# A change to a kernel

A Trainium2 kernel in raw Bass. Each change is traced through the code before it is run; then its result is given, and at the end why.

## The inputs

From the reference program:

~~~python
kernel_name = 'mk_dlrm_tower_d1_rec_r8_17b2c2'
~~~

The reference program's inputs, by name, type and shape:

~~~text
dense_ctx: float32 [2048, 16]
ids: int32 [2048, 32]
tbl_0: float32 [1000, 64]
tbl_1: float32 [125000, 64]
tbl_2: float32 [12500, 64]
tbl_3: float32 [1250, 64]
tbl_4: float32 [12500, 64]
tbl_5: float32 [125000, 64]
tbl_6: float32 [1000, 64]
tbl_7: float32 [12500, 64]
tbl_8: float32 [125000, 64]
tbl_9: float32 [1000, 64]
tbl_10: float32 [1000, 64]
tbl_11: float32 [1250, 64]
tbl_12: float32 [12500, 64]
tbl_13: float32 [12500, 64]
tbl_14: float32 [1250, 64]
tbl_15: float32 [1000, 64]
tbl_16: float32 [1250, 64]
tbl_17: float32 [12500, 64]
tbl_18: float32 [1250, 64]
tbl_19: float32 [12500, 64]
tbl_20: float32 [1000, 64]
tbl_21: float32 [1000, 64]
tbl_22: float32 [1000, 64]
tbl_23: float32 [12500, 64]
tbl_24: float32 [1250, 64]
tbl_25: float32 [1250, 64]
tbl_26: float32 [1250, 64]
tbl_27: float32 [1000, 64]
tbl_28: float32 [1250, 64]
tbl_29: float32 [1000, 64]
tbl_30: float32 [1000, 64]
tbl_31: float32 [1000, 64]
W_top1: float32 [512, 512]
b_top1: float32 [512]
W_top2: float32 [512, 256]
b_top2: float32 [256]
W_top3: float32 [256, 1]
L0_rec_kernel: float32 [64, 496, 64]
~~~

## The kernel

This version passes the check below.

~~~python
from contextlib import ExitStack
import concourse.bass as bass
from concourse import mybir
ALU = mybir.AluOpType
ACT = mybir.ActivationFunctionType
AX_X = mybir.AxisListType.X
F32 = mybir.dt.float32
F32R = mybir.dt.float32r
I32 = mybir.dt.int32
U32 = mybir.dt.uint32
P = 128
BANK = 512
QF = 4
SLOT = 16
QUAD_LEADS = (1, 1, 1, 1, 1, 1, 1, 1)
MLP_LEADS = (1, 1, 1, 1, 1, 1, 1, 1, 1)
LOW_AFTER = (1, 2, 3, 5)
WITHIN_AT = {7: 0, 18: 2, 26: 4, 31: 6, 32: 6}
T_RING = 3
SHARED_RING = 3
SUMMED_RING = 2
ACT_PAIRS = 8
K_LEAD, K_STEP = 10, 2
K_AHEAD = 3
MLP_SLOTS = ((0, 5), (0, 10), (0, 16), (0, 22), (0, 29), (1, 5), (1, 10), (1, 16), (1, 22))
GATHER_FROM, GATHER_STEP = 0.5, 0.85
FOLD = 8
KRING = 5
def plan(fields):
    quads = fields // QF
    kinds = [(i, j) for i in range(quads) for j in range(i + 1, quads)]
    for s, i in WITHIN_AT.items():
        kinds.insert(s, (i, None))
    slots, n = [], 0
    for i, j in kinds:
        if j is None:
            quad = [QF * i, QF * i + QF]
            crossing = [(q + a, q + b) for q in quad for a in (0, 1) for b in (2, 3)]
            beside = [(q + a, q + a + 1) for q in quad for a in (0, 2)]
            last = [s for s, x in WITHIN_AT.items() if x == i]
            pairs = crossing + beside if len(last) == 1 else crossing if len(slots) == last[0] else beside
        else:
            pairs = [(QF * i + a, QF * j + b) for a in range(QF) for b in range(QF)]
        slots.append((n, pairs, i, j))
        n += len(pairs)
    assert n == fields * (fields - 1) // 2 and len(slots) % T_RING == 0
    return slots
def runs(pairs):
    out = []
    for m, (i, _) in enumerate(pairs):
        if out and out[-1][0] == i:
            out[-1][2] += 1
        else:
            out.append([i, m, 1])
    return out
def dlrm_tower(nc, dense, ids, tables, W1, b1, W2, b2, W3, KT, out):
    B, DC = dense.shape
    NF = len(tables)
    D = tables[0].shape[1]
    H1, H2 = W2.shape
    TILES = B // P
    BODIES = TILES // 2
    NP = NF * (NF - 1) // 2
    QUADS = NF // QF
    KC = W1.shape[0] // P
    M1, M2 = H1 // P, H2 // P
    PB = 2 * P
    SLOTS = plan(NF)
    NS = len(SLOTS)
    assert NP + DC == KC * P and M1 == KC and D == P // 2 and TILES % 2 == 0
    uses = [[s for s, (_, pairs, _, _) in enumerate(SLOTS) if any(i // QF == q for i, _ in pairs)] for q in range(QUADS)]
    first_use, last_use = [min(x) for x in uses], [max(x) for x in uses]
    ERING = 4
    TR_AT = {1: (0, 2), 3: (0, 3), 8: (0, 4), 14: (0, 5), 20: (0, 6), 24: (0, 7), 27: (1, 0), 31: (1, 1)}
    CAST_AT = {3: (0, 4), 8: (0, 5), 14: (0, 6), 18: (0, 7), 21: (1, 0), 24: (1, 1), 28: (1, 2), 31: (1, 3)}
    START_CAST_AT = {0: 2, 2: 3}
    for s, (ahead, q) in TR_AT.items():
        before = q + QUADS * ahead - ERING
        assert before < 0 or s >= last_use[before]
        assert s < first_use[q] + NS * ahead
    GATHERS_AT = {}
    for q in range(QUADS):
        at = min(s for s, (_, _, i, j) in enumerate(SLOTS) if q in ((i, i + 1) if j is None else (j,)))
        GATHERS_AT.setdefault(at, []).append(q)
    WHOLE = [4, 12, 20]
    HALVED = [0, 8, 16, 24, 28, 30]
    SUMMED = sorted(WHOLE + HALVED)
    SHARED = [s for s in range(NS) if s not in SUMMED]
    assert all(len(SLOTS[s][1]) == SLOT for s in SUMMED)
    assert 2 * len(SUMMED) % SUMMED_RING == 0 and 2 * len(SHARED) % SHARED_RING == 0
    STEPS = D // FOLD
    def place(u, s):
        if s in SHARED:
            return (len(SHARED) * u + SHARED.index(s)) % SHARED_RING
        return SHARED_RING + (len(SUMMED) * u + SUMMED.index(s)) % SUMMED_RING
    def by_slot(items):
        at = {}
        for s, *item in items:
            at.setdefault(s % NS, []).append((s // NS, *item))
        return at
    SUM_AT = by_slot([(k + 3, k) for k in SUMMED])
    FOLD_AT = by_slot([(k + 4, k) for k in SUMMED])
    REDUCE_AT = by_slot([(k + 1 + (k + 1 in SUMMED), k) for k in SHARED])
    PAST = 1 + max(s for at in (SUM_AT, FOLD_AT, REDUCE_AT) for s in at if any(x[0] for x in at[s]))
    MLP = [("z", 1)] + [("layer1", m) for m in range(M1)] + [("layer2", m) for m in range(M2)] + [("layer3", 0), ("z", 0)]
    BATCHES = len(MLP)
    MLP_AT = {at: batch for batch, at in enumerate(MLP_SLOTS)}
    assert len(MLP_AT) == BATCHES and not any(s in TR_AT or s in SUM_AT for _, s in MLP_AT)
    QUAD_EVAC_AT = {(s - lead) % NS: (x[0] - (s < lead), x[1]) for (s, x), lead in zip(TR_AT.items(), QUAD_LEADS)}
    MLP_EVAC_AT = {(u, s - lead): batch for ((u, s), batch), lead in zip(MLP_AT.items(), MLP_LEADS)}
    def quads_before(s):
        return sum(x <= s for x in TR_AT)
    def batches_before(u, s):
        return sum(at < (u, s) for at in MLP_AT)
    ctx = ExitStack()
    with ctx:
        def sb(name, shape, dt):
            return ctx.enter_context(nc.sbuf_tensor(name, shape, dt))
        def sem(name):
            return ctx.enter_context(nc.semaphore(name))
        kst = sb("kst", [P, NP * D], F32R)
        E = sb("E", [P, 2, NF, D], F32)
        nat = sb("nat", [P, 2, QF, 2, D], F32R)
        eA = sb("eA", [P, ERING, QF, P], F32R)
        eB = sb("eB", [P, ERING, QF, P], F32R)
        prod = sb("prod", [P, SHARED_RING + SUMMED_RING, SLOT * D], F32)
        z = sb("z", [P, 2, KC * P], F32)
        mlp = sb("mlp", [P, (KC + M1 + M2) * PB + KC * H1 + M1 * H2], F32)
        mlp_at = 0
        def part(blocks, width):
            nonlocal mlp_at
            mlp_at += blocks * width
            return mlp[:, mlp_at - blocks * width:mlp_at].rearrange("p (k c) -> p k c", k=blocks)
        zT, h1T, h2T, w1, w2 = part(KC, PB), part(M1, PB), part(M2, PB), part(KC, H1), part(M1, H2)
        raw = [mlp[0:D, r * SLOT * D:(r + 1) * SLOT * D] for r in range(KRING)]
        w3 = sb("w3", [P, M2], F32)
        b1c = sb("b1c", [P, M1], F32)
        b2c = sb("b2c", [P, M2], F32)
        identr = sb("identr", [P, P], F32R)
        ident = identr[:, :].bitcast(F32)
        ident_start = z[:, 0, 0:P]
        idx = sb("idx", [P, 2, NF], I32)
        y = sb("y", [1, PB], F32)
        T = ctx.enter_context(nc.psum_tensor("T", [P, T_RING, SLOT * D], F32))
        psE = psM = ctx.enter_context(nc.psum_tensor("psE", [P, BANK], F32))
        psZ = ctx.enter_context(nc.psum_tensor("psZ", [P, SLOT, FOLD], F32))
        idx_in = [sem(f"idx_in{u}") for u in range(2)]
        gathered = [[sem(f"gathered{u}_{q}") for q in range(QUADS)] for u in range(2)]
        dense_in = [sem(f"dense_in{u}") for u in range(2)]
        weights_in = sem("weights_in")
        k_in = [sem(f"k_in{r}") for r in range(KRING)]
        kh_done = sem("kh_done")
        k_done = sem("k_done")
        ident_0 = sem("ident_0")
        ident_1 = sem("ident_1")
        identr_done = sem("identr_done")
        cast_done = sem("cast_done")
        low_done = sem("low_done")
        e_transposed = sem("e_transposed")
        a_done = sem("a_done")
        b_done = [sem(f"b_done{r}") for r in range(ERING)]
        t_ready = sem("t_ready")
        mult_done = sem("mult_done")
        dve_reduced = sem("dve_reduced")
        act_reduced = sem("act_reduced")
        summed = sem("summed")
        folded = sem("folded")
        halved = sem("halved")
        mlp_pe = sem("mlp_pe")
        mlp_act = sem("mlp_act")
        y_out = sem("y_out")
        def share(size):
            return size - ACT_PAIRS * size // SLOT
        def k_cols(s):
            return slice(SLOTS[s][0] * D, (SLOTS[s][0] + len(SLOTS[s][1])) * D)
        def k_before(s, lead):
            upto = [min(NS, lead + K_STEP * x) for x in (s - 1, s)]
            return range(upto[0] if s else 0, upto[1])
        def bodies(eng, body):
            body(0, True, False)
            with eng.Fori(1, BODIES - 1) as b:
                body(b, False, False)
            body(BODIES - 1, False, True)
        def ordinal(b, batch):
            return (b - 1) * BATCHES + 1 + batch
        END = ordinal(BODIES, 0)
        def free_bank(i):
            return T[:, i // 2, i % 2 * BANK:(i % 2 + 1) * BANK]
        def z_read(b, u):
            return ordinal(b, BATCHES - 1) + 1 if u == 0 else ordinal(b + 1, 0) + 1
        block = ctx.enter_context(nc.Block())
        @block.sync
        def _(sp):
            def load_k(c):
                if c >= KRING:
                    sp.wait_ge(k_done, c - KRING + 1)
                sp.dma_start(raw[c % KRING][:, 0:len(SLOTS[c][1]) * D], KT[:, k_cols(c)]).then_inc(k_in[c % KRING], 16)
            def load_idx(t, u):
                sp.dma_start(idx[:, u, :], ids[bass.ts(t, P), :]).then_inc(idx_in[u], 16)
            def load_dense(t, u):
                sp.dma_start(z[:, u, NP:NP + DC], dense[bass.ts(t, P), :]).then_inc(dense_in[u], 16)
            def swap_halves(Q, r):
                sp.wait_ge(a_done, Q + 1)
                sp.dma_start(eB[0:D, r].bitcast(F32), eA[D:P, r].bitcast(F32)).then_inc(b_done[r], 16)
                sp.dma_start(eB[D:P, r].bitcast(F32), eA[0:D, r].bitcast(F32)).then_inc(b_done[r], 16)
            def store_y(b, more=0):
                sp.wait_ge(mlp_act, ordinal(b, BATCHES - 2) + 1 + more)
                sp.dma_start(out[:, bass.ts(b - 1, PB)], y[:, :]).then_inc(y_out, 16)
            load_idx(0, 0)
            for c in range(KRING):
                load_k(c)
            load_idx(1, 1)
            for c in range(KRING, K_LEAD):
                load_k(c)
            swap_halves(0, 0)
            def body(b, first, last):
                for u in range(2):
                    t = 2 * b + u
                    for s in range(NS):
                        if first and u == 0:
                            for c in k_before(s, K_LEAD + KRING):
                                if c >= K_LEAD:
                                    load_k(c)
                            if s == 0:
                                swap_halves(1, 1)
                            if s == 2:
                                load_dense(0, 0)
                                load_dense(1, 1)
                            if s == 13:
                                sp.wait_ge(k_done, NS)
                                sp.dma_start(w1[:, :, :], W1.rearrange("(k p) m -> p k m", p=P)).then_inc(weights_in, 16)
                                sp.dma_start(w2[:, :, :], W2.rearrange("(k p) m -> p k m", p=P)).then_inc(weights_in, 16)
                                sp.dma_start(w3[:, :], W3).then_inc(weights_in, 16)
                                sp.dma_start(b1c[:, :], b1).then_inc(weights_in, 16)
                                sp.dma_start(b2c[:, :], b2).then_inc(weights_in, 16)
                        if s == (12, 30)[u] and not (first and u == 0) and not (last and u == 1):
                            sp.wait_ge(mlp_pe, z_read(b - 1 + u, 1 - u))
                            load_dense(t + 1, 1 - u)
                        if s == 26 and not last:
                            sp.wait_ge(mult_done, NS * t + max(GATHERS_AT) + 1)
                            load_idx(t + 2, u)
                        if s in TR_AT:
                            ahead, q = TR_AT[s]
                            if not (last and u == 1 and ahead):
                                swap_halves(QUADS * (t + ahead) + q, q % ERING)
                        if u == 1 and s == 26 and not first:
                            store_y(b)
            bodies(sp, body)
            store_y(BODIES, 1)
            sp.wait_ge(y_out, 16 * BODIES)
        @block.gpsimd
        def _(pool):
            def gather(u, start, end):
                for f in range(start, end):
                    nc.gpsimd.indirect_dma_start(
                        out=E[:, u, f, :], out_offset=None, in_=tables[f],
                        in_offset=bass.IndirectOffsetOnAxis(ap=idx[:, u, f:f + 1].bitcast(U32), axis=0),
                    ).then_inc(gathered[u][f // QF], 16)
            def low(Q, u, q):
                pool.wait_ge(cast_done, Q + 1)
                nc.gpsimd.tensor_tensor(nat[:, q % 2, :, 1, :], E[:, u, QF * q:QF * q + QF, :],
                                        nat[:, q % 2, :, 0, :].bitcast(F32), ALU.subtract).then_inc(low_done, 1)
            nc.gpsimd.memset(ident_start, 0.0).then_inc(ident_0, 1)
            pool.wait_ge(idx_in[0], 16)
            gather(0, 0, QF)
            pool.wait_ge(ident_0, 1)
            nc.gpsimd.affine_select(out=ident_start, in_=ident_start, compare_op=ALU.not_equal, fill=1.0,
                                    base=0, pattern=[[-1, P]], channel_multiplier=1).then_inc(ident_1, 1)
            for q in range(1, QUADS):
                gather(0, QF * q, QF * q + QF)
                if q in LOW_AFTER:
                    Q = LOW_AFTER.index(q)
                    low(Q, 0, Q)
            def halve(t, u, s):
                pool.wait_ge(mult_done, NS * t + s + 1)
                x = prod[:, place(u, s), :].rearrange("p (n h) -> p n h", h=D)
                nc.gpsimd.tensor_tensor(x[:, :, 0:D // 2], x[:, :, 0:D // 2], x[:, :, D // 2:D], ALU.add).then_inc(halved, 1)
            ORDER = [(k + 1, "halve", k) for k in HALVED] + [(0, "low", (0, 3))]
            ORDER += [(at + 1, "low", which) for at, which in CAST_AT.items() if at + 1 < 28]
            ORDER += [(GATHER_FROM + GATHER_STEP * f, "gather", f) for f in range(NF)]
            ORDER.sort(key=lambda x: x[0])
            def body(b, first, last):
                for u in range(2):
                    t = 2 * b + u
                    more = not (last and u == 1)
                    if not (first and u == 0):
                        low(QUADS * t + 2, u, 2)
                    if more:
                        pool.wait_ge(idx_in[1 - u], 16 * (b + 1 + u))
                        if not (first and u == 0):
                            pool.wait_ge(mult_done, NS * t)
                    for _, what, x in ORDER:
                        if what == "low" and (more or not x[0]) and not (first and u == 0 and x == (0, 3)):
                            low(QUADS * (t + x[0]) + x[1], u ^ x[0], x[1])
                        if what == "gather" and more:
                            gather(1 - u, x, x + 1)
                        if what == "halve" and not (first and u == 0):
                            halve(t, u, x)
            bodies(pool, body)
        @block.scalar
        def _(act):
            def cast_k(cs):
                for c in cs:
                    act.wait_ge(k_in[c % KRING], 16 * (c // KRING + 1))
                    nc.scalar.activation(kst[0:D, k_cols(c)], raw[c % KRING][:, 0:len(SLOTS[c][1]) * D],
                                         ACT.Copy).then_inc(kh_done, 1)
            def cast(Q, b, u, q, start=False):
                act.wait_ge(gathered[u][q], 16 * QF * (b + 1))
                if not start:
                    act.wait_ge(e_transposed, Q - 1)
                nc.scalar.activation(nat[:, q % 2, :, 0, :], E[:, u, QF * q:QF * q + QF, :],
                                     ACT.Copy).then_inc(cast_done, 1)
            def evacuate_quad(Q, q):
                act.wait_ge(e_transposed, Q + 1)
                fields = min(QF, NF - 1 - QF * q)
                nc.scalar.activation(eA[:, q % ERING, 0:fields, :],
                                     psE[:, 0:fields * P].rearrange("p (f b) -> p f b", b=P),
                                     ACT.Copy).then_inc(a_done, 1)
            def mlp_evacuate(b, batch):
                act.wait_ge(mlp_pe, ordinal(b, batch) + 1)
                what, m = MLP[batch]
                if what == "z":
                    last = nc.scalar.activation(zT[:, :, m * P:(m + 1) * P], psM[:, :].rearrange("p (k b) -> p k b", k=KC), ACT.Copy)
                elif what == "layer1":
                    last = nc.scalar.activation(h1T[:, m, :], psM[:, 0:PB], ACT.Relu, bias=b1c[:, m:m + 1])
                elif what == "layer2":
                    last = nc.scalar.activation(h2T[:, m, :], psM[:, 0:PB], ACT.Relu, bias=b2c[:, m:m + 1])
                else:
                    last = nc.scalar.activation(y[:, :], psM[0:1, 0:PB], ACT.Copy)
                last.then_inc(mlp_act, 1)
            def reduce(t, u, s):
                n, size = SLOTS[s][0], len(SLOTS[s][1])
                act.wait_ge(mult_done, NS * t + s + 1)
                for m in range(share(size), size):
                    x = prod[:, place(u, s), m * D:(m + 1) * D]
                    last = nc.scalar.activation(x, x, ACT.Copy, accum_out=z[:, u, n + m:n + m + 1])
                last.then_inc(act_reduced, 1)
            cast_k(range(0, 5))
            cast(0, 0, 0, 0, start=True)
            cast_k(range(5, 8))
            evacuate_quad(0, 0)
            cast_k(range(8, 9))
            cast(1, 0, 0, 1, start=True)
            def body(b, first, last):
                for u in range(2):
                    t = 2 * b + u
                    more = not (last and u == 1)
                    for s in range(NS):
                        if first and u == 0:
                            cast_k(c for c in k_before(s, K_LEAD + K_AHEAD) if c >= 9)
                            if s == 0:
                                evacuate_quad(1, 1)
                            if s in START_CAST_AT:
                                cast(START_CAST_AT[s], 0, 0, START_CAST_AT[s])
                        if s in QUAD_EVAC_AT:
                            ahead, q = QUAD_EVAC_AT[s]
                            if more or not ahead:
                                evacuate_quad(QUADS * (t + ahead) + q, q)
                        if s in CAST_AT:
                            ahead, q = CAST_AT[s]
                            if more or not ahead:
                                bb, uu = (b, u) if not ahead else (b, 1) if u == 0 else (b + 1, 0)
                                cast(QUADS * (t + ahead) + q, bb, uu, q)
                        batch = MLP_EVAC_AT.get((u, s))
                        if first and batch == BATCHES - 1:
                            act.wait_ge(weights_in, 5 * 16)
                        if batch is not None and (batch == BATCHES - 1 or not first):
                            mlp_evacuate(b, batch)
                        if u == 1 and s == 31 and not first:
                            act.wait_ge(y_out, 16 * b)
                        if s == 0 and not (first):
                            act.wait_ge(mlp_pe, z_read(b - 1, u))
                        if s in SHARED:
                            reduce(t, u, s)
            bodies(act, body)
            act.wait_ge(mlp_pe, END + 2)
            nc.scalar.activation(zT[:, :, P:PB], free_bank(0).rearrange("p (k b) -> p k b", k=KC), ACT.Copy).then_inc(mlp_act, 1)
            for m in range(M1):
                last = nc.scalar.activation(h1T[:, m, 0:P], psM[:, m * P:(m + 1) * P], ACT.Relu, bias=b1c[:, m:m + 1])
            last.then_inc(mlp_act, 1)
            for m in range(M1):
                act.wait_ge(mlp_pe, END + 3 + m)
                nc.scalar.activation(h1T[:, m, P:PB], free_bank(1 + m)[:, 0:P], ACT.Relu, bias=b1c[:, m:m + 1]).then_inc(mlp_act, 1)
            for m in range(M2):
                act.wait_ge(mlp_pe, END + 3 + M1 + m)
                nc.scalar.activation(h2T[:, m, :], free_bank((5 + m) % 6)[:, 0:PB], ACT.Relu, bias=b2c[:, m:m + 1]).then_inc(mlp_act, 1)
            act.wait_ge(mlp_pe, END + 3 + M1 + M2)
            nc.scalar.activation(y[:, :], free_bank(1)[0:1, 0:PB], ACT.Copy).then_inc(mlp_act, 1)
        @block.vector
        def _(dve):
            def low_k(c):
                dve.wait_ge(kh_done, c + 1)
                nc.vector.tensor_tensor(kst[D:P, k_cols(c)], raw[c % KRING][:, 0:len(SLOTS[c][1]) * D],
                                        kst[0:D, k_cols(c)].bitcast(F32), ALU.subtract).then_inc(k_done, 1)
            def multiply(b, t, u, s, first):
                _, pairs, i, j = SLOTS[s]
                for q in GATHERS_AT.get(s, []):
                    dve.wait_ge(gathered[u][q], 16 * QF * (b + 1))
                dve.wait_ge(t_ready, NS * t + s + 1)
                early = first and u == 0
                if s in SUMMED:
                    k = SUMMED.index(s)
                    if not (early and k < SUMMED_RING):
                        dve.wait_ge(summed, len(SUMMED) * t + k - SUMMED_RING + 1)
                else:
                    k = SHARED.index(s)
                    if not (early and k < SHARED_RING):
                        before = len(SHARED) * t + k - SHARED_RING + 1
                        dve.wait_ge(act_reduced, before)
                        dve.wait_ge(dve_reduced, before)
                p, t_slot = prod[:, place(u, s), :], T[:, s % T_RING, :]
                if j is not None:
                    last = nc.vector.tensor_tensor(
                        p.rearrange("p (i x) -> p i x", i=QF), t_slot.rearrange("p (i x) -> p i x", i=QF),
                        E[:, u, QF * j:QF * j + QF, :].rearrange("p f h -> p (f h)").unsqueeze(1).broadcast_to([P, QF, QF * D]),
                        ALU.mult)
                else:
                    two = E[:, u, QF * i:QF * i + 2 * QF, :]
                    x = 0
                    if len(pairs) >= SLOT // 2:
                        x = 8 * D
                        last = nc.vector.tensor_tensor(
                            p[:, 0:x].rearrange("p (q i x) -> p q i x", q=2, i=2), t_slot[:, 0:x].rearrange("p (q i x) -> p q i x", q=2, i=2),
                            two.rearrange("p (q f) h -> p q (f h)", q=2)[:, :, 2 * D:4 * D].unsqueeze(2).broadcast_to([P, 2, 2, 2 * D]),
                            ALU.mult)
                    if len(pairs) != SLOT // 2:
                        y = x + QF * D
                        last = nc.vector.tensor_tensor(
                            p[:, x:y].rearrange("p (k h) -> p k h", k=QF), t_slot[:, x:y].rearrange("p (k h) -> p k h", k=QF),
                            two.rearrange("p (k a) h -> p k a h", a=2)[:, :, 1, :], ALU.mult)
                last.then_inc(mult_done, 1)
            def reduce(t, u, s):
                n, size = SLOTS[s][0], len(SLOTS[s][1])
                k = share(size)
                dve.wait_ge(mult_done, NS * t + s + 1)
                nc.vector.tensor_reduce(z[:, u, n:n + k], prod[:, place(u, s), 0:k * D].rearrange("p (n h) -> p n h", h=D),
                                        AX_X, ALU.add).then_inc(dve_reduced, 1)
            def fold(t, u, s):
                n, size = SLOTS[s][0], len(SLOTS[s][1])
                k = SUMMED.index(s)
                dve.wait_ge(summed, len(SUMMED) * t + k + 1)
                nc.vector.tensor_reduce(z[:, u, n:n + size], psZ[:, :, :],
                                        AX_X, ALU.add).then_inc(folded, 1)
            def after_slot(t, u, s, first, past=False):
                for back, k in FOLD_AT.get(s, []):
                    if not (first and back) and not (past and not back):
                        fold(t - back, u ^ back, k)
                for back, k in REDUCE_AT.get(s, []):
                    if not (first and back) and not (past and not back):
                        reduce(t - back, u ^ back, k)
            for c in range(3):
                low_k(c)
            dve.wait_ge(ident_1, 1)
            nc.vector.tensor_copy(identr[:, :], ident_start).then_inc(identr_done, 1)
            def body(b, first, last):
                for u in range(2):
                    t = 2 * b + u
                    for s in range(NS):
                        if first and u == 0:
                            for c in k_before(s, K_LEAD):
                                if c >= 3:
                                    low_k(c)
                        multiply(b, t, u, s, first)
                        if s == 1 and not first:
                            dve.wait_ge(mlp_pe, z_read(b - 1, u))
                        after_slot(t, u, s, first and u == 0)
            bodies(dve, body)
            for s in range(PAST):
                after_slot(TILES, 0, s, False, past=True)
        @block.tensor
        def _(pe):
            def transpose_quad(Q, q, batches=None):
                pe.wait_ge(low_done, Q + 1)
                if not (isinstance(Q, int) and Q == 0):
                    pe.wait_ge(a_done, Q)
                if batches is not None:
                    pe.wait_ge(mlp_act, batches)
                for f in range(min(QF, NF - 1 - QF * q)):
                    last = nc.tensor.transpose(psE[:, f * P:(f + 1) * P].bitcast(F32R),
                                               nat[:, q % 2, f, :, :].rearrange("p a h -> p (a h)"), identr[:, :])
                last.then_inc(e_transposed, 1)
            def products(t, s, first):
                n, pairs = SLOTS[s][0], SLOTS[s][1]
                if first:
                    pe.wait_ge(k_done, s + 1)
                for q in range(QUADS):
                    if first_use[q] == s:
                        pe.wait_ge(b_done[q % ERING], 32 * (QUADS // ERING * t + q // ERING + 1))
                if not (first and s < T_RING):
                    pe.wait_ge(mult_done, NS * t + s - T_RING + 1)
                for i, m, w in runs(pairs):
                    o = T[:, s % T_RING, m * D:(m + w) * D]
                    rhs = kst[:, (n + m) * D:(n + m + w) * D]
                    nc.tensor.matmul(o, eA[:, i // QF % ERING, i % QF, :], rhs, start=True, stop=False)
                    last = nc.tensor.matmul(o, eB[:, i // QF % ERING, i % QF, :], rhs, start=False, stop=True)
                last.then_inc(t_ready, 1)
            def sum_products(t, u, s):
                j = SUMMED.index(s)
                steps = D // FOLD
                if s in HALVED and not (isinstance(t, int) and t == 0):
                    steps //= 2
                    pe.wait_ge(halved, len(HALVED) * (t - 1) + HALVED.index(s) + 1)
                else:
                    pe.wait_ge(mult_done, NS * t + s + 1)
                if not (isinstance(t, int) and t == 0 and j == 0):
                    pe.wait_ge(folded, len(SUMMED) * t + j)
                for k in range(steps):
                    x = prod[:, place(u, s), :].rearrange("p (n h) -> p n h", h=D)[:, :, k * FOLD:(k + 1) * FOLD]
                    last = nc.tensor.matmul(psZ[:, :, :], ident, x, start=(k == 0), stop=(k == steps - 1))
                last.then_inc(summed, 1)
            def transpose_z(t, u, b, bank):
                pe.wait_ge(dve_reduced, len(SHARED) * (t + 1))
                pe.wait_ge(act_reduced, len(SHARED) * (t + 1))
                pe.wait_ge(folded, len(SUMMED) * (t + 1))
                pe.wait_ge(dense_in[u], 16 * (b + 1 if u == 0 else b))
                for k in range(KC):
                    last = nc.tensor.transpose(bank[:, k * P:(k + 1) * P], z[:, u, k * P:(k + 1) * P], ident)
                last.then_inc(mlp_pe, 1)
            def layer(o, w, src, blocks, ready=None):
                for k in range(blocks):
                    if ready is not None:
                        pe.wait_ge(mlp_act, ready + k)
                    last = nc.tensor.matmul(o, w(k), src[:, k, :], start=(k == 0), stop=(k == blocks - 1))
                last.then_inc(mlp_pe, 1)
            def mlp_batch(b, batch, quads):
                what, m = MLP[batch]
                pe.wait_ge(a_done, quads)
                if not (isinstance(b, int) and b == 0):
                    pe.wait_ge(mlp_act, ordinal(b, batch))
                if what == "z":
                    transpose_z(2 * b - m, m, b, psM)
                elif what == "layer1":
                    layer(psM[:, 0:PB], lambda k: w1[:, k, m * P:(m + 1) * P], zT, KC)
                elif what == "layer2":
                    layer(psM[:, 0:PB], lambda k: w2[:, k, m * P:(m + 1) * P], h1T, M1)
                else:
                    layer(psM[0:1, 0:PB], lambda k: w3[:, k:k + 1], h2T, M2)
            pe.wait_ge(identr_done, 1)
            transpose_quad(0, 0)
            transpose_quad(1, 1)
            def body(b, first, last):
                for u in range(2):
                    t = 2 * b + u
                    more = not (last and u == 1)
                    for s in range(NS):
                        products(t, s, first and u == 0)
                        if s in TR_AT:
                            ahead, q = TR_AT[s]
                            if more or not ahead:
                                batches = batches_before(u, s)
                                if first and batches < BATCHES:
                                    batches = None
                                else:
                                    batches = ordinal(b, batches)
                                transpose_quad(QUADS * (t + ahead) + q, q, batches)
                        for back, k in SUM_AT.get(s, []):
                            if not (first and u == 0 and back):
                                sum_products(t - back, u ^ back, k)
                        if (u, s) in MLP_AT:
                            batch = MLP_AT[u, s]
                            if first and batch == BATCHES - 1:
                                pe.wait_ge(weights_in, 5 * 16)
                            if batch == BATCHES - 1 or not first:
                                mlp_batch(b, batch, QUADS * t + 2 + quads_before(s))
            bodies(pe, body)
            def layer1_even(m):
                for k in range(KC):
                    last = nc.tensor.matmul(psM[:, m * P:(m + 1) * P], w1[:, k, m * P:(m + 1) * P], zT[:, k, 0:P],
                                            start=(k == 0), stop=(k == KC - 1))
                return last
            pe.wait_ge(mlp_act, END)
            for m in range(M1 // 2):
                layer1_even(m)
            for s in range(PAST):
                for back, k in SUM_AT.get(s, []):
                    if back:
                        sum_products(TILES - back, 1, k)
            for m in range(M1 // 2, M1):
                last = layer1_even(m)
            last.then_inc(mlp_pe, 1)
            transpose_z(TILES - 1, 1, BODIES, free_bank(0))
            pe.wait_ge(mlp_act, END + 1)
            for m in range(M1):
                layer(free_bank(1 + m)[:, 0:P], lambda k: w1[:, k, m * P:(m + 1) * P], zT[:, :, P:PB], KC)
            for m in range(M2):
                layer(free_bank((5 + m) % 6)[:, 0:PB], lambda k: w2[:, k, m * P:(m + 1) * P], h1T, M1, END + 3)
            layer(free_bank(1)[0:1, 0:PB], lambda k: w3[:, k:k + 1], h2T, M2, END + 3 + M1)
def kernel(**inputs):
    import numpy as np
    import concourse.bacc as bacc
    from concourse.bass_utils import run_bass_kernel_spmd
    nc = bacc.Bacc("TRN2", target_bir_lowering=False, num_devices=1)
    arrays = {}
    def given(name, a):
        a = np.ascontiguousarray(a)
        arrays[name] = a
        return nc.dram_tensor(name, a.shape, mybir.dt.from_np(a.dtype), kind="ExternalInput").ap()
    fields = inputs["ids"].shape[1]
    args = [given(n, inputs[n]) for n in ("dense_ctx", "ids")]
    args.append([given(f"tbl_{f}", inputs[f"tbl_{f}"]) for f in range(fields)])
    order = [i * (fields - 1) - i * (i - 1) // 2 + j - i - 1 for _, pairs, _, _ in plan(fields) for i, j in pairs]
    W1 = np.asarray(inputs["W_top1"])
    args += [given("W_top1", np.concatenate([W1[order], W1[len(order):]])), given("b_top1", np.asarray(inputs["b_top1"]).reshape(-1, P).T),
             given("W_top2", inputs["W_top2"]), given("b_top2", np.asarray(inputs["b_top2"]).reshape(-1, P).T),
             given("W_top3", np.asarray(inputs["W_top3"]).reshape(-1, P).T)]
    k = np.asarray(inputs["L0_rec_kernel"])
    args.append(given("K_T", k.transpose(2, 1, 0)[:, order].reshape(k.shape[2], -1)))
    batch = inputs["ids"].shape[0]
    out = nc.dram_tensor("y_out_dram", (1, batch), F32, kind="ExternalOutput").ap()
    dlrm_tower(nc, *args, out)
    r = run_bass_kernel_spmd(nc, [arrays], core_ids=[0])
    return r.results[0]["y_out_dram"].reshape(batch, 1)
~~~

## The check

Each version is built for the chip and then run in the instruction-level simulator with its race detector on. The run must end, and the outputs must be finite and agree with the reference within bounds. A version can fail by a data race, a semaphore race, a deadlock, NaN or inf, wrong values, a read of memory that it has not written, or a refusal by the build. The simulator fills memory that was never written with NaN and refuses most reads of bytes that still belong to an earlier tile. The race detector takes semaphore waits and drains, with what follows from them, as order. Queue order serves between TensorE's matmuls and transposes, except in the row-tile case below; on another engine it does not order a compute instruction's write after an earlier compute instruction's read, whatever the distance. It also counts as data races, when nothing orders them, two engines on one PSUM bank and 32-partition quadrant, reads included; two matmuls from different row tiles of one tiling mode into one bank and quadrant; and two Pool instructions in which different Q7 cores both read or both write the same 16 partitions, the cores being counted from each operand's start partition. A wait on an engine's compute instruction covers its earlier compute instructions. Most reads of SBUF or PSUM bytes last written under another tensor's name are refused, padding included.

## Change 1, to the kernel above

~~~diff
--- before.py
+++ after.py
@@ -20,8 +20,9 @@
 SHARED_RING = 3
 SUMMED_RING = 2
 ACT_PAIRS = 8
-K_LEAD, K_STEP = 10, 2
+K_LEAD, K_STEP = 11, 2
 K_AHEAD = 3
+K_GPSIMD, K_GPSIMD_AT = 28, 14.9
 MLP_SLOTS = ((0, 5), (0, 10), (0, 16), (0, 22), (0, 29), (1, 5), (1, 10), (1, 16), (1, 22))
 GATHER_FROM, GATHER_STEP = 0.5, 0.85
 FOLD = 8
@@ -72,7 +73,7 @@
     first_use, last_use = [min(x) for x in uses], [max(x) for x in uses]
     ERING = 4
     TR_AT = {1: (0, 2), 3: (0, 3), 8: (0, 4), 14: (0, 5), 20: (0, 6), 24: (0, 7), 27: (1, 0), 31: (1, 1)}
-    CAST_AT = {3: (0, 4), 8: (0, 5), 14: (0, 6), 18: (0, 7), 21: (1, 0), 24: (1, 1), 28: (1, 2), 31: (1, 3)}
+    CAST_AT = {4: (0, 4), 8: (0, 5), 14: (0, 6), 18: (0, 7), 21: (1, 0), 24: (1, 1), 28: (1, 2), 31: (1, 3)}
     START_CAST_AT = {0: 2, 2: 3}
     for s, (ahead, q) in TR_AT.items():
         before = q + QUADS * ahead - ERING
@@ -82,8 +83,8 @@
     for q in range(QUADS):
         at = min(s for s, (_, _, i, j) in enumerate(SLOTS) if q in ((i, i + 1) if j is None else (j,)))
         GATHERS_AT.setdefault(at, []).append(q)
-    WHOLE = [4, 12, 20]
-    HALVED = [0, 8, 16, 24, 28, 30]
+    WHOLE = [4, 12, 16, 20]
+    HALVED = [1, 8, 24, 28, 30]
     SUMMED = sorted(WHOLE + HALVED)
     SHARED = [s for s in range(NS) if s not in SUMMED]
     assert all(len(SLOTS[s][1]) == SLOT for s in SUMMED)
@@ -151,6 +152,7 @@
         k_in = [sem(f"k_in{r}") for r in range(KRING)]
         kh_done = sem("kh_done")
         k_done = sem("k_done")
+        k_done_pool = sem("k_done_pool")
         ident_0 = sem("ident_0")
         ident_1 = sem("ident_1")
         identr_done = sem("identr_done")
@@ -193,7 +195,10 @@
         def _(sp):
             def load_k(c):
                 if c >= KRING:
-                    sp.wait_ge(k_done, c - KRING + 1)
+                    if c - KRING < K_GPSIMD:
+                        sp.wait_ge(k_done, c - KRING + 1)
+                    else:
+                        sp.wait_ge(k_done_pool, c - KRING - K_GPSIMD + 1)
                 sp.dma_start(raw[c % KRING][:, 0:len(SLOTS[c][1]) * D], KT[:, k_cols(c)]).then_inc(k_in[c % KRING], 16)
             def load_idx(t, u):
                 sp.dma_start(idx[:, u, :], ids[bass.ts(t, P), :]).then_inc(idx_in[u], 16)
@@ -227,7 +232,8 @@
                                 load_dense(0, 0)
                                 load_dense(1, 1)
                             if s == 13:
-                                sp.wait_ge(k_done, NS)
+                                sp.wait_ge(k_done, K_GPSIMD)
+                                sp.wait_ge(k_done_pool, NS - K_GPSIMD)
                                 sp.dma_start(w1[:, :, :], W1.rearrange("(k p) m -> p k m", p=P)).then_inc(weights_in, 16)
                                 sp.dma_start(w2[:, :, :], W2.rearrange("(k p) m -> p k m", p=P)).then_inc(weights_in, 16)
                                 sp.dma_start(w3[:, :], W3).then_inc(weights_in, 16)
@@ -275,9 +281,15 @@
                 pool.wait_ge(mult_done, NS * t + s + 1)
                 x = prod[:, place(u, s), :].rearrange("p (n h) -> p n h", h=D)
                 nc.gpsimd.tensor_tensor(x[:, :, 0:D // 2], x[:, :, 0:D // 2], x[:, :, D // 2:D], ALU.add).then_inc(halved, 1)
+            def low_k():
+                for c in range(K_GPSIMD, NS):
+                    pool.wait_ge(kh_done, c + 1)
+                    nc.gpsimd.tensor_tensor(kst[D:P, k_cols(c)], raw[c % KRING][:, 0:len(SLOTS[c][1]) * D],
+                                            kst[0:D, k_cols(c)].bitcast(F32), ALU.subtract).then_inc(k_done_pool, 1)
             ORDER = [(k + 1, "halve", k) for k in HALVED] + [(0, "low", (0, 3))]
             ORDER += [(at + 1, "low", which) for at, which in CAST_AT.items() if at + 1 < 28]
             ORDER += [(GATHER_FROM + GATHER_STEP * f, "gather", f) for f in range(NF)]
+            ORDER.append((K_GPSIMD_AT, "k", None))
             ORDER.sort(key=lambda x: x[0])
             def body(b, first, last):
                 for u in range(2):
@@ -292,6 +304,8 @@
                     for _, what, x in ORDER:
                         if what == "low" and (more or not x[0]) and not (first and u == 0 and x == (0, 3)):
                             low(QUADS * (t + x[0]) + x[1], u ^ x[0], x[1])
+                        if what == "k" and first and u == 0:
+                            low_k()
                         if what == "gather" and more:
                             gather(1 - u, x, x + 1)
                         if what == "halve" and not (first and u == 0):
@@ -458,7 +472,7 @@
                     for s in range(NS):
                         if first and u == 0:
                             for c in k_before(s, K_LEAD):
-                                if c >= 3:
+                                if 3 <= c < K_GPSIMD:
                                     low_k(c)
                         multiply(b, t, u, s, first)
                         if s == 1 and not first:
@@ -482,7 +496,10 @@
             def products(t, s, first):
                 n, pairs = SLOTS[s][0], SLOTS[s][1]
                 if first:
-                    pe.wait_ge(k_done, s + 1)
+                    if s < K_GPSIMD:
+                        pe.wait_ge(k_done, s + 1)
+                    else:
+                        pe.wait_ge(k_done_pool, s - K_GPSIMD + 1)
                 for q in range(QUADS):
                     if first_use[q] == s:
                         pe.wait_ge(b_done[q % ERING], 32 * (QUADS // ERING * t + q // ERING + 1))
~~~

### Trace

1. Hunks in order.
- `K_LEAD` 10→11: shifts `k_before` on SP (lead 16), ScalarE (lead 14) and VectorE (lead 11); new `K_GPSIMD, K_GPSIMD_AT = 28, 14.9`.
- `CAST_AT` key 3→4: ScalarE cast of quad 4, Pool `low` key 4→5.
- `WHOLE`, `HALVED`: `SUMMED`, `SHARED`, `place`, `SUM_AT`, `FOLD_AT`, `REDUCE_AT`, asserts, `prod`, `psZ`.
- New semaphore `k_done_pool`; SP `load_k` and the weight load wait on it.
- Pool `low_k`: reads `raw` and `kst[0:D]`, writes `kst[D:P]`, chunks 28..32.
- VectorE `low_k` limited to c<28; TensorE `products` waits split.

2. Shapes. `TR_AT` has quads 0..7, so QUADS=8, NF=32; 28 crossings plus 5 within-slots give NS=33. D=64. Kinds: slots 0-6 are (0,1)..(0,7), 7 within, 8-13 (1,*), 14-17 (2,3)..(2,6), 18 within, 26, 31, 32 within. Slots 1 and 16 are crossings with 16 pairs, so the `SUMMED` assert holds.

3. Asserts. `SUMMED`=[1,4,8,12,16,20,24,28,30], 9 entries; `SHARED` has 24; 18%2=0 and 48%3=0. `SUM_AT` keys: 4,7,11,15,19,23,27,31,0. `MLP_AT` slots 5,10,16,22,29 meet neither these nor `TR_AT`. `REDUCE_AT`: 0→2, 2→3, 3→5, 5→6. All asserts pass.

4. Are Pool's new operands legal? All three are in SBUF. Both inputs start at partition 0 (`raw` is `mlp[0:D]`, and `kst[0:D]`), as the equal-start rule asks. The float32r output with a bitcast input is the form of Pool's `low` into `nat`. The output starts at partition 64 with 64 partitions, reached through dim 0. Whether Pool accepts an output start that differs from its inputs' start, the Trainium skill does not say; a refusal remains a small possibility.

5. K-chunk order, tile 0: is there a cycle? ScalarE prologue casts 0..8, slot 0 casts 9..13, slot s casts 12+2s and 13+2s, ending at slot 10 with 32. VectorE: slot 0 handles 3..10, slot s handles 9+2s and 10+2s, slot 9 handles only 27. SP prologue loads 0..10: load 10 waits `k_done>=6`, which needs VectorE chunk 5 and ScalarE cast 5, both before any multiply. ScalarE slot 0 cast 13 needs load 13, which needs `k_done>=9`, chunk 8 from VectorE's slot 0. SP issues `swap_halves(0, 0)` before the body, and `a_done` 1 comes from the ScalarE prologue. At slot 1, ScalarE casts 14 and 15; load 15 (SP slot 0) needs chunk 10, done in VectorE slot 0. Load 32 waits `k_done>=28`: chunk 27, cast at ScalarE slot 8. The largest `c - KRING` is 27, so the `k_done_pool` branch of `load_k` never runs. No cycle among these three engines.

6. Pool `low_k` at 14.9 waits `kh_done>=33`, ScalarE slot 10. Does ScalarE up to slot 10 need later Pool work? It needs `e_transposed` for quads 4 (evac slot 7) and casts 4, 5; Pool `low` 4 sits at key 5, `low` 5 at key 9, both earlier. SP at `s == 13` blocks on `k_done_pool>=5`; before it, SP has swapped quad 4 at slot 8. TensorE up to slot 14 needs `b_done` only for quads 0, 1, 2. Pool `low` 6 at key 15 follows `low_k` and needs cast 6 at ScalarE slot 14, which does not need SP's slot 14. The chain resolves.

7. `CAST_AT` move: `cast(4)` waits `e_transposed>=3` before overwriting `nat[:, 0]`, and is read after `low_done>=5` at TensorE slot 8. In later tiles Pool `low` 4 at key 5 comes after `halve` of slot 1 at key 2 (`mult_done>=NS*t+2`), which does not depend on it. Counts of `cast_done` stay in quad order.

8. `prod` ring with slot 0 shared. VectorE multiply 5 (k=3) waits `dve_reduced>=1`: reduce 0 ran at slot 2. Multiply 6 needs reduce 2, run at slot 3. Across tiles, multiply 0 needs slot 29's reduce: 30 is summed, so it runs at slot 31. Summed: multiply 8 needs sum of 1 (TensorE slot 4); multiply 30 needs sum of 24 (slot 27); next tile's multiply 1 needs sum of 28 (slot 31). `halved` counts follow `HALVED.index`, sorted. The ring closes.

9. `z` writes moved by slot 0. ScalarE: `if s == 0 and not (first): act.wait_ge(mlp_pe, z_read(b - 1, u))` precedes `reduce` in the same slot. VectorE waits at `s == 1` and first writes this tile's `z` at slot 2. The first fold is now at slot 5. Both are covered.

10. Pool `low_k` against other engines. Reads of `raw` and `kst[0:D]` follow `kh_done>=c+1`. TensorE reads `kst` chunk s≥28 after `k_done_pool>=s-27`: 1 for slot 28, 5 for slot 32. Weights overwrite `mlp` after `k_done>=28` and `k_done_pool>=5`. `raw` slots 3,4,0,1,2 for chunks 28..32 are not reloaded. The first `zT` write comes after `weights_in`. All ordered.

11. Pool neighbours of `low_k`. The five `low_k` instructions all read partitions 0-63 and write 64-127 from the same starts; the same cores serve the same partitions, so they do not conflict with each other. Gathers apart, the earlier neighbour in `ORDER` is `low(5)` at key 9. It writes `nat` on partitions 0-127: core 4 writes 64-79. In `low_k`, counted from the output's start 64, core 0 writes 64-79. Different cores write the same 16 partitions, which the check counts as a race unless the two are ordered.

12. Is `low(5)` ordered before `low_k(28)`? Pool never waits on `low_done`. `low_k(28)` waits `kh_done>=29`, cast at ScalarE slot 8 (casts 28, 29). At that point ScalarE has seen `e_transposed>=5` (evac quad 4, slot 7), which covers only `low_done>=5`, that is `low(4)`. `cast(5)` itself comes after `cast_k` in slot 8, so cast 28 cannot imply `low(5)`. Via `k_in`: load 28 waits `k_done>=24`, VectorE slot 7, which also precedes `low(5)`. Unordered.

13. The later neighbour is `low(6)` at key 15. It waits `cast_done>=7`; ScalarE never waits on `k_done_pool`, and its slot-14 cast depends on TensorE progress that needs only quads ≤2 in `eB`, not SP past slot 13. `low(6)` writes `nat` 64-127 with cores 4-7 while `low_k(32)` writes `kst` 64-127 with cores 0-3. A second unordered pair. The Trainium skill, GPSIMD Engine Reference, states that consecutive Pool instructions are no barrier between Q7 cores. The existing Pool tensor instructions all span 128 partitions from 0, so this mismatch is new.

14. Weighing. No deadlock, count error or wrong value was found. The missing order between `low(5)` and `low_k(28)` holds on every schedule and is met in tile 0; the `low(6)` pair follows. A build refusal of the shifted Pool output would come earlier but is unsupported by any known rule. Forecast: a data race between Pool instructions on partitions 64-127.

Verdict before the run: it fails with a data race (chance of passing: 24 in 100).

### Result

The version failed with a data race.

~~~text
RaceCondition: Serialization hazard (Pool instruction with Q7 core 4 writing SBUF partitions 64-79 then Pool instruction with Q7 core 0 writing SBUF partitions 64-79): the earlier instruction is Pool instruction #55 and engine Pool is only synchronized with Pool instructions through #50 when the current instruction issues; two Q7 cores both reading, or both writing, the same 16 SBUF partitions at the same time can corrupt data and hang the Pool engine (seen on trn2 hardware). Make the Pool engine wait for the earlier instruction's completion before it issues the current one.
Earlier instruction:
I-534 :  PL TensorTensor wait:S[cast_done]>=6 out=[dt.float32r@nat_set+576:[[1024, 128], [128, 4], [1, 64]]] in=[dt.float32@E_set+1280:[[4096, 128], [1, 256]], dt.float32@nat_set+512:[[1024, 128], [128, 4], [1, 64]]] op=AluOpType.subtract  update:S[low_done]++1
Current instruction:
I-557 :  PL TensorTensor wait:S[kh_done]>=29 out=[dt.float32r@kst_set+2059520:[[31744, 64], [1, 1024]]] in=[dt.float32@mlp_set+3072:[[5632, 64], [1, 1024]], dt.float32@kst_set+27904:[[31744, 64], [1, 1024]]] op=AluOpType.subtract  update:S[k_done_pool]++1
~~~

## Trying a fix

Steps 11 to 13 found this. I-534 is `low(5)`, writing `nat` at `cast_done>=6`; I-557 is `low_k` chunk 28, at `kh_done>=29`. Cores 4 and 0 share partitions 64-79, unordered. Pool needs completion waits before and after `low_k`, the latter for `low(6)`.

~~~diff
--- before.py
+++ after.py
@@ -306,5 +306,7 @@
                             low(QUADS * (t + x[0]) + x[1], u ^ x[0], x[1])
                         if what == "k" and first and u == 0:
+                            pool.wait_ge(low_done, len(LOW_AFTER) + sum(not ahead and at + 1 < K_GPSIMD_AT for at, (ahead, _) in CAST_AT.items()))
                             low_k()
+                            pool.wait_ge(k_done_pool, NS - K_GPSIMD)
                         if what == "gather" and more:
                             gather(1 - u, x, x + 1)
~~~

The first wait evaluates to 4 + 2 = 6, exactly the `low` instructions Pool has issued, so `low(5)` is complete before chunk 28. The second counts all five chunks before `low(6)`. Both waits count only earlier Pool increments, so neither adds a cycle, and later `low_done` increments follow the wait. The five chunks share one core mapping. A fault hidden in the moved summed slots remains possible, but their ring counts close. Chance of passing: 88 in 100.

The patched version passed the check.

The run confirms that the patched version passes, in the simulator and not on a chip. The patch cures the fault with real completion waits. Neither wait was tested alone, so the need for the closing one is not proven by a run. It gives up Pool overlap at both ends of `low_k`: the gather at key 14.95 is now issued only after chunk 32 completes, although the hazard concerns only the later `low`.

## Why change 1 failed

The rule comes from the check and the message: two Pool instructions in which different Q7 cores both write the same 16 partitions need a completion wait or an explicit drain between them, with cores counted from each operand's start. Shared bytes are not required. Before the change every Pool compute operand started at partition 0, so the cores matched and this rule asked for no wait. The message reports corruption and hangs seen on trn2.

The trace in hindsight. Steps 11 and 12 decided it.

Step 5 has one false number: "chunk 27, cast at ScalarE slot 8". Slot s casts 12+2s and 13+2s, so chunk 27 is cast at slot 7. The finding of no cycle still holds.

The result settles the open doubt of step 4: the build accepts a Pool output that starts at partition 64 with inputs that start at 0. The patched version passes with no wait on completion added between the five chunks, which agrees with step 11. The pair in step 13 was not reached in the failing run.

To carry over. When work moves onto Pool with an operand that starts at a partition other than 0, count the Q7 cores from that operand's start and compare them with the Pool instructions before and after it, gathers included. Where different cores both read, or both write, the same 16 partitions, look for waits that put the earlier instruction's completion before the later instruction, directly or through other engines, even if the tensors differ.
